# Gather pacing on the GpSimd queue and additional PE warm-keeping matmuls around the second tile's embedding and MLP stages

A Trainium2 kernel in raw Bass, reviewed for correctness before it was run.

## The reference

~~~python
import numpy as np
import jax
import jax.numpy as jnp
def _softmax(x, axis=-1):
    return jax.nn.softmax(x, axis=axis)
def _gelu(x):
    return jax.nn.gelu(x, approximate=True)
def _silu(x):
    return jax.nn.silu(x)
def _sigmoid(x):
    return jax.nn.sigmoid(x)
def _layernorm(x, axis=-1, eps=1e-05):
    m = jnp.mean(x, axis=axis, keepdims=True)
    v = jnp.var(x, axis=axis, keepdims=True)
    return (x - m) / jnp.sqrt(v + eps)
def _scatter_add(tgt, idx, src, axis=0):
    return tgt.at[idx].add(src)
def _segment_sum(src, seg, n):
    return jax.ops.segment_sum(src, seg, n)
kernel_name = 'mk_rec_standalone_d1_rec_r8_ae1365'
def setup_inputs(seed: int=0):
    np.random.seed(seed)
    _w = jnp.asarray
    def _rec_inputs():
        import jax
        import jax.numpy as jnp
        _rk = jax.random.key(seed)
        r_interactions = jnp.stack([jax.random.randint(jax.random.fold_in(jax.random.fold_in(_rk, 1), 0), (2048,), 1, 9997, jnp.int32), jax.random.randint(jax.random.fold_in(jax.random.fold_in(_rk, 1), 1), (2048,), 7, 1250, jnp.int32)], axis=1)
        return r_interactions
    r_interactions = _rec_inputs()
    def _L0_rec_setup():
        import jax, jax.numpy as jnp
        import numpy as np
        NUM_USERS = 12500
        NUM_ITEMS = 1250
        USER_DIM = 32
        ITEM_DIM = 32
        H1 = 128
        H2 = 128
        BATCH = 512
        key = jax.random.key(seed)
        ks = jax.random.split(key, 10)
        interactions = jax.random.randint(ks[0], (BATCH, 2), 0, NUM_ITEMS, dtype=jnp.int64)
        users_emb_w = jax.random.normal(ks[1], (NUM_USERS, USER_DIM), dtype=jnp.float32)
        items_emb_w = jax.random.normal(ks[2], (NUM_ITEMS, ITEM_DIM), dtype=jnp.float32)
        d_in = USER_DIM + ITEM_DIM
        w1 = jax.random.normal(ks[3], (H1, d_in), dtype=jnp.float32) / np.sqrt(d_in)
        b1 = jnp.zeros((H1,), dtype=jnp.float32)
        w2 = jax.random.normal(ks[4], (H2, H1), dtype=jnp.float32) / np.sqrt(H1)
        b2 = jnp.zeros((H2,), dtype=jnp.float32)
        head_in = NUM_ITEMS + H2
        w_head = jax.random.normal(ks[5], (NUM_ITEMS, head_in), dtype=jnp.float32) / np.sqrt(head_in)
        b_head = jnp.zeros((NUM_ITEMS,), dtype=jnp.float32)
        return {'interactions': interactions, 'users_emb_w': users_emb_w, 'items_emb_w': items_emb_w, 'w1': w1, 'b1': b1, 'w2': w2, 'b2': b2, 'w_head': w_head, 'b_head': b_head}
    _L0_rec_all = _L0_rec_setup()
    _L0_rec_in = {k: v for k, v in _L0_rec_all.items() if k in ('users_emb_w', 'items_emb_w', 'w1', 'b1', 'w2', 'b2', 'w_head', 'b_head')}
    del _L0_rec_all
    return {'r_interactions': r_interactions, 'L0_rec_users_emb_w': _L0_rec_in['users_emb_w'], 'L0_rec_items_emb_w': _L0_rec_in['items_emb_w'], 'L0_rec_w1': _L0_rec_in['w1'], 'L0_rec_b1': _L0_rec_in['b1'], 'L0_rec_w2': _L0_rec_in['w2'], 'L0_rec_b2': _L0_rec_in['b2'], 'L0_rec_w_head': _L0_rec_in['w_head'], 'L0_rec_b_head': _L0_rec_in['b_head']}
def reference(r_interactions, L0_rec_users_emb_w, L0_rec_items_emb_w, L0_rec_w1, L0_rec_b1, L0_rec_w2, L0_rec_b2, L0_rec_w_head, L0_rec_b_head):
    import jax
    import jax.numpy as jnp
    def _L0_rec_ref(interactions, users_emb_w, items_emb_w, w1, b1, w2, b2, w_head, b_head):
        import jax, jax.numpy as jnp
        import numpy as np
        NUM_USERS = 12500
        NUM_ITEMS = 1250
        USER_DIM = 32
        ITEM_DIM = 32
        H1 = 128
        H2 = 128
        BATCH = 512
        users = interactions[:, 0]
        items = interactions[:, 1]
        all_embed = jnp.concatenate([users_emb_w[users], items_emb_w[items]], axis=1)
        h = jax.nn.relu(all_embed @ w1.T + b1)
        h = jax.nn.relu(h @ w2.T + b2)
        cross = jax.nn.one_hot(items, NUM_ITEMS, dtype=h.dtype)
        head_in = jnp.concatenate([cross, h], axis=1)
        return jax.nn.sigmoid(head_in @ w_head.T + b_head)
    y = _L0_rec_ref(r_interactions, L0_rec_users_emb_w, L0_rec_items_emb_w, L0_rec_w1, L0_rec_b1, L0_rec_w2, L0_rec_b2, L0_rec_w_head, L0_rec_b_head)
    return y
_drawn_inputs = setup_inputs
def setup_inputs(seed=0):
    import zlib
    import numpy as np
    out = dict(_drawn_inputs(seed))
    spreads = {'L0_rec_b1': (0.0, 0.8), 'L0_rec_b2': (0.0, 0.762), 'L0_rec_b_head': (0.0, 0.1)}
    factors = {}
    for name, (base, spread) in spreads.items():
        noise = np.random.default_rng([zlib.crc32(name.encode()), seed]).standard_normal(out[name].shape)
        drawn = base * np.exp(spread * noise) if base else spread * noise
        out[name] = jnp.asarray(drawn.astype(out[name].dtype))
    for name, factor in factors.items():
        out[name] = (out[name] * factor).astype(out[name].dtype)
    return out
~~~

## The kernel before

This version passed the check below.

~~~python
from contextlib import ExitStack
import concourse.bass as bass
from concourse import mybir
P = 128
BANK = 512
SLOTS = 2
IN_FLIGHT = 4
LEAD = 5
EARLY = 6
WARM = 3
WARM_SHORT = (4, 3)
HALVED = tuple(range(1, 14))
STORED_WHOLE = (9, 10, 11)
ITEM_FIRST = 2
ALU = mybir.AluOpType
ACT = mybir.ActivationFunctionType
F32 = mybir.dt.float32
F32R = mybir.dt.float32r
I32 = mybir.dt.int32
def rec_head_kernel(nc, pairs, user_rows, item_rows, w1T, b1, w2T, b2, w_hiddenT, b_head, out):
    B = pairs.shape[0]
    UD = user_rows.shape[1]
    K1, H1 = w1T.shape
    H2, N = w_hiddenT.shape
    ID = K1 - UD
    ITEM_ROW = ID + N
    ROW = UD + ITEM_ROW
    TILES = B // P
    LAST = TILES - 1
    LO_ROW = 32
    chunks = [(c, min(BANK, N - c)) for c in range(0, N, BANK)]
    halves = [(0, N // 2), (N // 2, N - N // 2)]
    BANKS = len(chunks)
    parts = [halves if t in HALVED else chunks for t in range(TILES)]
    stores = [[(0, N)] if t in STORED_WHOLE else parts[t] for t in range(TILES)]
    def parts_until(t):
        return sum(len(p) for p in parts[:t + 1])
    def banks_until(t):
        return sum(BANKS for u in range(t + 1) if u not in HALVED)
    assert B % P == 0 and H1 == P and H2 == P and 2 * K1 == P and item_rows.shape[1] == ITEM_ROW
    assert TILES > IN_FLIGHT and LAST % 2 == 1 and EARLY % SLOTS == 0
    assert all(parts_until(t) == 2 * t + 3 for t in range(LAST - 1))
    pairs_v = pairs.rearrange("(p t) c -> p (t c)", p=P)
    out_v = out.rearrange("(p t) n -> p (t n)", p=P)
    bias_v = b_head.rearrange("(a n) -> a n", a=1)
    with ExitStack() as ctx:
        def sb(name, shape, dt):
            return ctx.enter_context(nc.sbuf_tensor(name, shape, dt))
        def psum(name, shape, dt):
            return ctx.enter_context(nc.psum_tensor(name, shape, dt))
        def sem(name):
            return ctx.enter_context(nc.semaphore(name))
        rows = sb("rows", [P, TILES * ROW], F32)
        idx = sb("idx", [P, TILES * 2], I32)
        ident = sb("ident", [P, P], F32)
        w1T_f = sb("w1T_f", [2 * K1, H1], F32)
        w1T_hi = sb("w1T_hi", [2 * K1, H1], F32R)
        w1T_lo = sb("w1T_lo", [2 * K1, H1], F32R)
        w2T_sb = sb("w2T_sb", [H1, H2], F32)
        b12_rows = sb("b12_rows", [2, P], F32)
        b12_sb = sb("b12_sb", [P, 2], F32)
        w_hid_f = sb("w_hid_f", [H2, N], F32)
        w_hid_hi = sb("w_hid_hi", [H2, N], F32R)
        w_hid_lo = sb("w_hid_lo", [H2, N], F32R)
        bias_f = sb("bias_f", [LO_ROW + 1, N], F32)
        bias_hi = sb("bias_hi", [LO_ROW + 1, N], F32R)
        bias_parts = sb("bias_parts", [P, N], F32R)
        bias_sel = sb("bias_sel", [P, P], F32R)
        warm = sb("warm", [P, 1], F32)
        warm_pe = sb("warm_pe", [P, BANK], F32)
        emb = sb("emb", [P, 2 * K1], F32)
        embT = sb("embT", [2 * K1, P], F32R)
        h1T = sb("h1T", [H1, P], F32)
        h2T_f = sb("h2T_f", [H2, P], F32)
        h2T_hi = [sb(f"h2T_hi{s}", [H2, P], F32R) for s in range(SLOTS)]
        h2T_lo = [sb(f"h2T_lo{s}", [H2, P], F32R) for s in range(SLOTS)]
        acc = [psum(f"acc{s}", [P, BANKS * BANK], F32) for s in range(SLOTS)]
        ps_x = psum("ps_x", [P, BANK], F32)
        ps_h = psum("ps_h", [P, BANK], F32)
        s_idx = sem("s_idx")
        s_w1 = sem("s_w1")
        s_w2 = sem("s_w2")
        s_b12 = sem("s_b12")
        s_b12_T = sem("s_b12_T")
        s_b12_sb = sem("s_b12_sb")
        s_hidden = sem("s_hidden")
        s_bhead = sem("s_bhead")
        s_rows = [sem(f"s_rows{t}") for t in range(TILES)]
        s_zero = sem("s_zero")
        s_ident = sem("s_ident")
        s_const = sem("s_const")
        s_warm_pe = sem("s_warm_pe")
        s_hid_hi = sem("s_hid_hi")
        s_hid_f = sem("s_hid_f")
        s_hid_lo = sem("s_hid_lo")
        s_bias_hi = sem("s_bias_hi")
        s_bias_hi_row = sem("s_bias_hi_row")
        s_bias_lo_row = sem("s_bias_lo_row")
        s_w1_parts = sem("s_w1_parts")
        s_emb_hi = sem("s_emb_hi")
        s_emb = sem("s_emb")
        s_xT = sem("s_xT")
        s_embT = sem("s_embT")
        s_l1 = sem("s_l1")
        s_h1 = sem("s_h1")
        s_l2 = sem("s_l2")
        s_h2_hi = sem("s_h2_hi")
        s_h2 = sem("s_h2")
        s_h2_lo = sem("s_h2_lo")
        s_acc = sem("s_acc")
        s_sum = sem("s_sum")
        s_prob = sem("s_prob")
        s_out = sem("s_out")
        s_bank_acc = sem("s_bank_acc")
        def second_layer(t):
            return (ps_x if t == 0 else ps_h)[:, P:2 * P]
        def embedding(t):
            return rows[:, t * ROW:t * ROW + K1]
        def logits(t, c=0, n=N):
            return rows[:, t * ROW + K1 + c:t * ROW + K1 + c + n]
        block = ctx.enter_context(nc.Block())
        @block.sync
        def _(sp):
            sp.dma_start(idx[:], pairs_v).then_inc(s_idx, 16)
            sp.dma_start(w_hid_f[:], w_hiddenT).then_inc(s_hidden, 16)
            for half in range(2):
                sp.dma_start(w1T_f[half * K1:(half + 1) * K1, :], w1T).then_inc(s_w1, 16)
            sp.dma_start(w2T_sb[:], w2T).then_inc(s_w2, 16)
            for t in range(TILES):
                for i, (c, n) in enumerate(stores[t][:-1] if t == LAST else stores[t]):
                    sp.wait_ge(s_prob, parts_until(t) if t in STORED_WHOLE else parts_until(t - 1) + i + 1)
                    sp.dma_start(out_v[:, t * N + c:t * N + c + n], logits(t, c, n)).then_inc(s_out, 16)
            sp.wait_ge(s_out, 16 * sum(len(s) for s in stores))
        @block.gpsimd
        def _(pool):
            pool.wait_ge(s_zero, 1)
            nc.gpsimd.affine_select(out=ident[:], in_=ident[:], compare_op=ALU.not_equal, fill=1.0, base=0,
                                    pattern=[[-1, P]], channel_multiplier=1).then_inc(s_ident, 1)
            pool.wait_ge(s_idx, 16)
            def item_gather(t):
                if t >= LEAD:
                    pool.wait_ge(s_embT, t - LEAD + 1)
                elif t >= IN_FLIGHT:
                    pool.wait_ge(s_rows[t - IN_FLIGHT], 32)
                at = t * ROW
                nc.gpsimd.indirect_dma_start(
                    out=rows[:, at + UD:at + ROW], out_offset=None, in_=item_rows,
                    in_offset=bass.IndirectOffsetOnAxis(ap=idx[:, 2 * t + 1:2 * t + 2], axis=0),
                ).then_inc(s_rows[t], 16)
            def user_gather(t):
                at = t * ROW
                nc.gpsimd.indirect_dma_start(
                    out=rows[:, at:at + UD], out_offset=None, in_=user_rows,
                    in_offset=bass.IndirectOffsetOnAxis(ap=idx[:, 2 * t:2 * t + 1], axis=0),
                ).then_inc(s_rows[t], 16)
            for t in range(TILES):
                if t < ITEM_FIRST:
                    item_gather(t)
                if t + 1 >= ITEM_FIRST and t < LAST:
                    item_gather(t + 1)
                user_gather(t)
        @block.vector
        def _(dve):
            nc.vector.memset(ident[:], 0.0).then_inc(s_zero, 1)
            nc.vector.memset(warm_pe[:], 0.0).then_inc(s_warm_pe, 1)
            nc.vector.memset(warm[:], 0.0).then_inc(s_const, 1)
            nc.vector.memset(bias_sel[:].bitcast(F32), 0.0).then_inc(s_const, 1)
            nc.vector.memset(bias_parts[:].bitcast(F32), 0.0).then_inc(s_const, 1)
            dve.wait_ge(s_const, 3)
            nc.vector.memset(bias_sel[0:1, :].bitcast(F32), 1.0).then_inc(s_const, 1)
            nc.vector.memset(bias_sel[LO_ROW:LO_ROW + 1, :].bitcast(F32), 1.0).then_inc(s_const, 1)
            dve.wait_ge(s_bhead, 32)
            nc.vector.tensor_copy(bias_hi[LO_ROW:LO_ROW + 1, :], bias_f[LO_ROW:LO_ROW + 1, :]).then_inc(s_bias_hi, 1)
            dve.wait_ge(s_bias_hi, 1)
            nc.vector.tensor_tensor(bias_parts[LO_ROW:LO_ROW + 1, :], bias_f[LO_ROW:LO_ROW + 1, :],
                                    bias_hi[LO_ROW:LO_ROW + 1, :].bitcast(F32),
                                    ALU.subtract).then_inc(s_bias_lo_row, 1)
            dve.wait_ge(s_b12_T, 1)
            nc.vector.tensor_copy(b12_sb[:], ps_h[:, 0:2]).then_inc(s_b12_sb, 1)
            dve.wait_ge(s_w1, 32)
            nc.vector.tensor_copy(w1T_hi[:], w1T_f[:]).then_inc(s_w1_parts, 1)
            dve.wait_ge(s_w1_parts, 1)
            nc.vector.tensor_tensor(w1T_lo[:], w1T_f[:], w1T_hi[:].bitcast(F32), ALU.subtract).then_inc(s_w1_parts, 1)
            def split_hidden(i):
                c, n = chunks[i]
                dve.wait_ge(s_hid_hi, i + 1)
                dve.wait_ge(s_hid_f, i + 1)
                nc.vector.tensor_tensor(w_hid_lo[:, c:c + n], acc[1][:, c:c + n], w_hid_hi[:, c:c + n].bitcast(F32),
                                        ALU.subtract).then_inc(s_hid_lo, 1)
            def split_emb(t):
                dve.wait_ge(s_rows[t], 32)
                if t >= 1:
                    dve.wait_ge(s_xT, t)
                nc.vector.tensor_copy(emb[:, 0:K1].bitcast(F32R), embedding(t)).then_inc(s_emb_hi, 1)
                dve.wait_ge(s_emb_hi, t + 1)
                nc.vector.tensor_tensor(emb[:, K1:2 * K1], embedding(t), emb[:, 0:K1], ALU.subtract).then_inc(s_emb, 1)
            def copy_embT(t):
                dve.wait_ge(s_xT, t + 1)
                nc.vector.tensor_copy(embT[:], ps_x[:, 0:P]).then_inc(s_embT, 1)
            def split_h2(t):
                dve.wait_ge(s_h2, t + 1)
                nc.vector.tensor_tensor(h2T_lo[t % SLOTS][:], h2T_f[:], h2T_hi[t % SLOTS][:].bitcast(F32),
                                        ALU.subtract).then_inc(s_h2_lo, 1)
            def add_rows(t):
                for i in range(len(parts[t])):
                    add_part(t, i)
            def add_part(t, i):
                c, n = parts[t][i]
                if t in HALVED:
                    dve.wait_ge(s_acc, t)
                else:
                    dve.wait_ge(s_bank_acc, banks_until(t - 1) + i + 1)
                nc.vector.tensor_tensor(logits(t, c, n), acc[t % SLOTS][:, c:c + n], logits(t, c, n),
                                        ALU.add).then_inc(s_sum, 1)
            split_hidden(0)
            split_emb(0)
            copy_embT(0)
            split_hidden(1)
            split_hidden(2)
            split_h2(0)
            add_part(0, 0)
            split_emb(1)
            add_part(0, 1)
            copy_embT(1)
            add_part(0, 2)
            split_emb(2)
            copy_embT(2)
            split_h2(1)
            split_emb(3)
            copy_embT(3)
            for t in range(2, EARLY):
                add_part(t - 1, 0)
                split_h2(t)
                add_part(t - 1, 1)
                split_emb(t + 2)
                copy_embT(t + 2)
            for t in range(EARLY, LAST - 1):
                add_part(t - 1, 0)
                split_h2(t)
                split_emb(t + 2)
                add_part(t - 1, 1)
                copy_embT(t + 2)
            add_part(LAST - 2, 0)
            split_h2(LAST - 1)
            add_part(LAST - 2, 1)
            split_h2(LAST)
            add_rows(LAST - 1)
            add_rows(LAST)
        @block.scalar
        def _(act):
            act.dma_start(bias_f[LO_ROW:LO_ROW + 1, :], bias_v).then_inc(s_bhead, 16)
            act.dma_start(bias_f[0:1, :], bias_v).then_inc(s_bhead, 16)
            act.dma_start(b12_rows[0:1, :], b1.rearrange("(a p) -> a p", a=1)).then_inc(s_b12, 16)
            act.dma_start(b12_rows[1:2, :], b2.rearrange("(a p) -> a p", a=1)).then_inc(s_b12, 16)
            act.wait_ge(s_const, 1)
            nc.scalar.activation(warm[:], warm[:], ACT.Sigmoid)
            act.wait_ge(s_const, 3)
            act.wait_ge(s_bhead, 32)
            nc.scalar.activation(bias_parts[0:1, :], bias_f[0:1, :], ACT.Copy).then_inc(s_bias_hi_row, 1)
            act.wait_ge(s_hidden, 16)
            for c, n in chunks:
                nc.scalar.activation(w_hid_hi[:, c:c + n], w_hid_f[:, c:c + n], ACT.Copy).then_inc(s_hid_hi, 1)
                nc.scalar.activation(acc[1][:, c:c + n], w_hid_f[:, c:c + n], ACT.Copy).then_inc(s_hid_f, 1)
            def relu_1(t):
                act.wait_ge(s_l1, t + 1)
                nc.scalar.activation(h1T[:], ps_h[:, 0:P], ACT.Relu, bias=b12_sb[:, 0:1]).then_inc(s_h1, 1)
            def relu_2(t):
                act.wait_ge(s_l2, t + 1)
                nc.scalar.activation(h2T_hi[t % SLOTS][:], second_layer(t), ACT.Relu,
                                     bias=b12_sb[:, 1:2]).then_inc(s_h2_hi, 1)
                if t >= 1:
                    act.wait_ge(s_h2_lo, t)
                nc.scalar.activation(h2T_f[:], second_layer(t), ACT.Relu, bias=b12_sb[:, 1:2]).then_inc(s_h2, 1)
            def sigmoid(t, i):
                c, n = parts[t][i]
                act.wait_ge(s_sum, parts_until(t - 1) + i + 1)
                nc.scalar.activation(logits(t, c, n), logits(t, c, n), ACT.Sigmoid).then_inc(s_prob, 1)
            act.wait_ge(s_b12_sb, 1)
            relu_1(0)
            relu_2(0)
            sigmoid(0, 0)
            sigmoid(0, 1)
            relu_1(1)
            sigmoid(0, 2)
            relu_2(1)
            relu_1(2)
            relu_2(2)
            for t in range(2, LAST):
                relu_1(t + 1)
                sigmoid(t - 1, 0)
                relu_2(t + 1)
                sigmoid(t - 1, 1)
            for t in range(LAST - 1, TILES):
                for i in range(len(parts[t])):
                    sigmoid(t, i)
            c, n = parts[LAST][-1]
            act.wait_ge(s_prob, parts_until(LAST))
            act.dma_start(out_v[:, LAST * N + c:LAST * N + c + n], logits(LAST, c, n)).then_inc(s_out, 16)
        @block.tensor
        def _(pe):
            def transpose(t):
                pe.wait_ge(s_emb, t + 1)
                nc.tensor.transpose(ps_x[:, 0:P], emb[:], ident[:]).then_inc(s_xT, 1)
            def layer_1(t):
                pe.wait_ge(s_embT, t + 1)
                nc.tensor.matmul(ps_h[:, 0:P], w1T_hi[:], embT[:], start=True, stop=False)
                nc.tensor.matmul(ps_h[:, 0:P], w1T_lo[:], embT[:], start=False, stop=True).then_inc(s_l1, 1)
            def next_layer_1(t):
                pe.wait_ge(s_h2, t)
                layer_1(t)
            def layer_2(t, sums=second_layer(1)):
                pe.wait_ge(s_h1, t + 1)
                nc.tensor.matmul(sums, w2T_sb[:], h1T[:], start=True, stop=True).then_inc(s_l2, 1)
            def one_pass(s, h, w, first, end, banks=chunks):
                for c, n in banks:
                    last = nc.tensor.matmul(acc[s][:, c:c + n], h, w[:, c:c + n], start=first, stop=end)
                return last
            def bias_pass(t, banks=chunks):
                if t == 1:
                    pe.wait_ge(s_hid_lo, BANKS)
                one_pass(t, bias_sel[:], bias_parts, True, False, banks)
            def hi_pass(t, s):
                pe.wait_ge(s_h2_hi, t + 1)
                one_pass(s, h2T_hi[s][:], w_hid_hi, False, False)
            def hi_lo_pass(s):
                one_pass(s, h2T_hi[s][:], w_hid_lo, False, False)
            def lo_pass(t, s):
                pe.wait_ge(s_h2_lo, t + 1)
                one_pass(s, h2T_lo[s][:], w_hid_hi, False, True).then_inc(s_acc, 1)
            def bank_bias(t, i):
                s = t % SLOTS
                c, n = chunks[i]
                pe.wait_ge(s_sum, parts_until(t - SLOTS))
                nc.tensor.matmul(acc[s][:, c:c + n], bias_sel[:], bias_parts[:, c:c + n], start=True, stop=False)
            def bank_hi(t, i):
                s = t % SLOTS
                c, n = chunks[i]
                pe.wait_ge(s_h2_hi, t + 1)
                nc.tensor.matmul(acc[s][:, c:c + n], h2T_hi[s][:], w_hid_hi[:, c:c + n], start=False, stop=False)
                if t == 0:
                    pe.wait_ge(s_hid_lo, i + 1)
                nc.tensor.matmul(acc[s][:, c:c + n], h2T_hi[s][:], w_hid_lo[:, c:c + n], start=False, stop=False)
            def bank_lo(t, i):
                s = t % SLOTS
                c, n = chunks[i]
                pe.wait_ge(s_h2_lo, t + 1)
                nc.tensor.matmul(acc[s][:, c:c + n], h2T_lo[s][:], w_hid_hi[:, c:c + n],
                                 start=False, stop=True).then_inc(s_bank_acc, 1)
            def bank_head(t, i):
                if t >= SLOTS:
                    bank_bias(t, i)
                bank_hi(t, i)
                bank_lo(t, i)
            def warm_up(count, cols):
                for _ in range(count):
                    nc.tensor.matmul(acc[0][:, 0:cols], warm_pe[:, 0:P], warm_pe[:, 0:cols], start=True, stop=True)
            pe.wait_ge(s_warm_pe, 1)
            warm_up(WARM, BANK)
            pe.wait_ge(s_ident, 1)
            pe.wait_ge(s_b12, 32)
            nc.tensor.transpose(ps_h[:, 0:2], b12_rows[:], ident[0:2, 0:2]).then_inc(s_b12_T, 1)
            for bank, count in enumerate(WARM_SHORT):
                pe.wait_ge(s_hid_hi, bank + 1)
                warm_up(count, P)
            transpose(0)
            warm_up(3, P)
            pe.wait_ge(s_w1_parts, 2)
            layer_1(0)
            pe.wait_ge(s_const, 5)
            pe.wait_ge(s_bias_hi_row, 1)
            pe.wait_ge(s_bias_lo_row, 1)
            bias_pass(0)
            pe.wait_ge(s_w2, 16)
            layer_2(0, second_layer(0))
            bias_pass(1)
            bank_hi(0, 0)
            bank_hi(0, 1)
            bank_lo(0, 0)
            bank_hi(0, 2)
            bank_lo(0, 1)
            bank_lo(0, 2)
            pe.wait_ge(s_h2, 1)
            transpose(1)
            layer_1(1)
            layer_2(1)
            pe.wait_ge(s_sum, parts_until(0))
            one_pass(0, bias_sel[:], bias_parts, True, False)
            transpose(2)
            hi_pass(1, 1)
            next_layer_1(2)
            hi_lo_pass(1)
            layer_2(2)
            transpose(3)
            lo_pass(1, 1)
            for t in range(2, EARLY):
                s = t % SLOTS
                if t > 2:
                    pe.wait_ge(s_sum, parts_until(t - SLOTS))
                    one_pass(s, bias_sel[:], bias_parts, True, False)
                next_layer_1(t + 1)
                hi_pass(t, s)
                hi_lo_pass(s)
                layer_2(t + 1)
                lo_pass(t, s)
                transpose(t + 2)
            with pe.Fori(EARLY // 2, LAST // 2) as i:
                for s in range(SLOTS):
                    t = 2 * i + s
                    pe.wait_ge(s_sum, 4 * i + (2 * s - 1))
                    one_pass(s, bias_sel[:], bias_parts, True, False)
                    next_layer_1(t + 1)
                    hi_pass(t, s)
                    hi_lo_pass(s)
                    layer_2(t + 1)
                    transpose(t + 2)
                    lo_pass(t, s)
            bank_bias(LAST - 1, 0)
            next_layer_1(LAST)
            bank_hi(LAST - 1, 0)
            layer_2(LAST)
            bank_lo(LAST - 1, 0)
            bank_head(LAST - 1, 1)
            bank_head(LAST - 1, 2)
            bank_head(LAST, 0)
            bank_head(LAST, 1)
            bank_head(LAST, 2)
def kernel(r_interactions, L0_rec_users_emb_w, L0_rec_items_emb_w, L0_rec_w1, L0_rec_b1, L0_rec_w2, L0_rec_b2,
           L0_rec_w_head, L0_rec_b_head):
    import numpy as np
    import concourse.bacc as bacc
    from concourse.bass_utils import run_bass_kernel_spmd
    n_items = L0_rec_w_head.shape[0]
    head = np.asarray(L0_rec_w_head)
    arrays = {
        "pairs": np.asarray(r_interactions),
        "user_rows": np.asarray(L0_rec_users_emb_w),
        "item_rows": np.concatenate([np.asarray(L0_rec_items_emb_w), head[:, :n_items].T], axis=1),
        "w1T": np.asarray(L0_rec_w1).T,
        "b1": np.asarray(L0_rec_b1),
        "w2T": np.asarray(L0_rec_w2).T,
        "b2": np.asarray(L0_rec_b2),
        "w_hiddenT": head[:, n_items:].T,
        "b_head": np.asarray(L0_rec_b_head),
    }
    arrays = {name: np.ascontiguousarray(a) for name, a in arrays.items()}
    nc = bacc.Bacc("TRN2", target_bir_lowering=False, num_devices=1)
    args = [nc.dram_tensor(name, a.shape, mybir.dt.from_np(a.dtype), kind="ExternalInput").ap()
            for name, a in arrays.items()]
    args.append(nc.dram_tensor("probs", (r_interactions.shape[0], n_items), F32, kind="ExternalOutput").ap())
    rec_head_kernel(nc, *args)
    r = run_bass_kernel_spmd(nc, [arrays], core_ids=[0])
    return r.results[0]["probs"]
~~~

## The change

The change re-paces the row gathers. From tile 4 on, every item gather waits on consumed embeddings, with a lead of 4 for the early tiles and 5 afterwards, and the last two tiles issue their item gather next to their own user gather. It also keeps the PE array's clock from dropping during tile 1's serial chain of transpose, layer 1 and layer 2. To do so it issues short zero matmuls into an unused column range of `ps_x` while the PE would otherwise wait on the Vector and Scalar engines.

~~~diff
--- before.py
+++ after.py
@@ -3,16 +3,17 @@
 from concourse import mybir
 P = 128
 BANK = 512
 SLOTS = 2
-IN_FLIGHT = 4
+FIRST_LEAD = 4
 LEAD = 5
 EARLY = 6
 WARM = 3
 WARM_SHORT = (4, 3)
 HALVED = tuple(range(1, 14))
 STORED_WHOLE = (9, 10, 11)
 ITEM_FIRST = 2
+ITEM_LAST = 14
 ALU = mybir.AluOpType
 ACT = mybir.ActivationFunctionType
 F32 = mybir.dt.float32
 F32R = mybir.dt.float32r
@@ -37,9 +38,9 @@
         return sum(len(p) for p in parts[:t + 1])
     def banks_until(t):
         return sum(BANKS for u in range(t + 1) if u not in HALVED)
     assert B % P == 0 and H1 == P and H2 == P and 2 * K1 == P and item_rows.shape[1] == ITEM_ROW
-    assert TILES > IN_FLIGHT and LAST % 2 == 1 and EARLY % SLOTS == 0
+    assert TILES > LEAD > FIRST_LEAD and LAST % 2 == 1 and EARLY % SLOTS == 0
     assert all(parts_until(t) == 2 * t + 3 for t in range(LAST - 1))
     pairs_v = pairs.rearrange("(p t) c -> p (t c)", p=P)
     out_v = out.rearrange("(p t) n -> p (t n)", p=P)
     bias_v = b_head.rearrange("(a n) -> a n", a=1)
@@ -137,12 +138,10 @@
             nc.gpsimd.affine_select(out=ident[:], in_=ident[:], compare_op=ALU.not_equal, fill=1.0, base=0,
                                     pattern=[[-1, P]], channel_multiplier=1).then_inc(s_ident, 1)
             pool.wait_ge(s_idx, 16)
             def item_gather(t):
-                if t >= LEAD:
-                    pool.wait_ge(s_embT, t - LEAD + 1)
-                elif t >= IN_FLIGHT:
-                    pool.wait_ge(s_rows[t - IN_FLIGHT], 32)
+                if t >= FIRST_LEAD:
+                    pool.wait_ge(s_embT, t + 1 - (FIRST_LEAD if t < EARLY + 1 else LEAD))
                 at = t * ROW
                 nc.gpsimd.indirect_dma_start(
                     out=rows[:, at + UD:at + ROW], out_offset=None, in_=item_rows,
                     in_offset=bass.IndirectOffsetOnAxis(ap=idx[:, 2 * t + 1:2 * t + 2], axis=0),
@@ -153,11 +152,11 @@
                     out=rows[:, at:at + UD], out_offset=None, in_=user_rows,
                     in_offset=bass.IndirectOffsetOnAxis(ap=idx[:, 2 * t:2 * t + 1], axis=0),
                 ).then_inc(s_rows[t], 16)
             for t in range(TILES):
-                if t < ITEM_FIRST:
+                if t < ITEM_FIRST or t >= ITEM_LAST:
                     item_gather(t)
-                if t + 1 >= ITEM_FIRST and t < LAST:
+                if ITEM_FIRST <= t + 1 < ITEM_LAST:
                     item_gather(t + 1)
                 user_gather(t)
         @block.vector
         def _(dve):
@@ -353,8 +352,11 @@
                 bank_lo(t, i)
             def warm_up(count, cols):
                 for _ in range(count):
                     nc.tensor.matmul(acc[0][:, 0:cols], warm_pe[:, 0:P], warm_pe[:, 0:cols], start=True, stop=True)
+            def stay_warm(count):
+                for _ in range(count):
+                    nc.tensor.matmul(ps_x[:, 2 * P:3 * P], warm_pe[:, 0:P], warm_pe[:, 0:P], start=True, stop=True)
             pe.wait_ge(s_warm_pe, 1)
             warm_up(WARM, BANK)
             pe.wait_ge(s_ident, 1)
             pe.wait_ge(s_b12, 32)
@@ -379,10 +381,13 @@
             bank_hi(0, 2)
             bank_lo(0, 1)
             bank_lo(0, 2)
             pe.wait_ge(s_h2, 1)
+            stay_warm(3)
             transpose(1)
+            stay_warm(4)
             layer_1(1)
+            stay_warm(3)
             layer_2(1)
             pe.wait_ge(s_sum, parts_until(0))
             one_pass(0, bias_sel[:], bias_parts, True, False)
             transpose(2)
~~~

## The check

The check is the build for the chip, then a run in the instruction-level simulator with its race detector on. The run must end, and the outputs must be finite and agree with the reference within bounds. The ways it can end:

A. it passes
B. a data race: two accesses to the same memory (SBUF, PSUM or DRAM) that nothing orders, a PSUM bank conflict among them
C. a semaphore race: a wait that different increments can meet, or an increment or clear that is not ordered with a wait and can change what the wait sees
D. deadlock or hang: instructions wait on each other for ever, whether the build finds the cycle, the simulator stops, or the run times out
E. NaN or inf turns up in an output or on the way
F. wrong values: finite, but they differ from the reference by more than the check allows
G. a read of memory that was never written or still holds another tile's data, or an access out of bounds
H. the build refuses the kernel: no space, an operand or instruction that the hardware rules do not allow, or a check of the builder such as low-precision accumulation
I. the chip stops the program with an error

## The review, before the run

**PSUM bank of `ps_x` (highest risk).** `acc[0]` and `acc[1]` take three banks each. `ps_x` and `ps_h` take one each, so all eight are used. `stay_warm` writes `ps_x[:, 2 * P:3 * P]`. Those columns are never read, but they lie in the same 2 KiB bank and the same partitions as two live regions:
- `ps_x[:, 0:P]`, written by the transposes and read by DVE in `copy_embT`;
- `ps_x[:, P:2*P]`, which is `second_layer(0)`, read by ACT in `relu_2(0)`.

The Trainium skill's PSUM page says two engines must be kept apart by bank and quadrant. Disjoint columns do not help.

The three call sites:

1. `stay_warm(3)` before `transpose(1)`. `pe.wait_ge(s_h2, 1)` shows that both reads of `relu_2(0)` are over. `layer_1(0)` already waited for `s_embT >= 1`, so `copy_embT(0)` is over. Safe.
2. `stay_warm(4)` after `transpose(1)`. The transpose raises `s_xT` to 2. That releases DVE's `dve.wait_ge(s_xT, t + 1)` and `tensor_copy(embT[:], ps_x[:, 0:P])`. The PE goes straight into four writes of the same bank with no wait between. The next PE wait is `s_embT >= 2` inside `layer_1(1)`, which comes after the four matmuls. Nothing orders these writes with the DVE read in either direction.
3. `stay_warm(3)` after `layer_1(1)`. The PE has passed `s_embT >= 2`, so the copy is over. `relu_1(1)` reads `ps_h`, and the next reader of `ps_x` needs `transpose(2)`, which is later on the PE. Safe.

DVE's program order puts `add_part(0, 1)` between `split_emb(1)` and `copy_embT(1)`. That may delay the copy by roughly (120 + 512)/0.96 ≈ 660 ns, but it is not a semaphore. The transpose itself starts only after `split_emb(1)`, so the warm matmuls probably land around the copy.

The older code separates banks, not only bytes. `next_layer_1` waits on `s_h2` although `layer_1` writes columns 0:P and `relu_2` reads P:2P. `transpose(1)` likewise waits for `s_h2 >= 1`. Site 2 breaks that discipline.

**Written bits.** `start=True` in `stay_warm` clears the bits of the `ps_x` bank. No open accumulation group lives there: transposes and `layer_2(0)` are single matmuls. The data of `transpose(1)` is kept, so the values in the copy do not depend on the bits.

**Gather coverage.** Items 0 and 1 go in their own trips, items 2 to 13 in trips 1 to 12, and items 14 and 15 in their own trips. Trip 13 issues only the user gather. Each tile gets exactly two increments of 16 on `s_rows[t]`, matching the wait for 32.

**Gather waits.**
- Items 4, 5 and 6 wait for `s_embT` of 1, 2 and 3.
- Items 7 and 8 wait for 3 and 4, and item 15 for 11.
- Item 5 needs tile 1, fully issued in trip 1. Item 6 needs tile 2, fully issued in trip 2. Item 15 needs tile 10.

No cycle through DVE or PE appears: `transpose(2)` waits for `s_sum >= 3`, which needs only tiles 0 and 1. Every wait is at least as strict as before. `s_embT` is raised only by DVE, in order.

**Buffers.** Each tile has its own range of `rows`, so a delayed gather overwrites nothing live. `warm_pe` is zeroed before `pe.wait_ge(s_warm_pe, 1)` and never rewritten.

**Shapes and build.** `warm_pe[:, 0:P]` against itself gives 128×128 fp32 into columns 256:384 of a 512-column bank. This is the same operand form as `warm_up`. `IN_FLIGHT` has no remaining use, and the new assertion holds with 16 > 5 > 4.

**Numerics.** No output operand changes in value. Only the bank collision could corrupt `embT`.

Least trusted place: `stay_warm(4)` between `transpose(1)` and `layer_1(1)`. The remaining chance of a pass rests on the detector comparing bytes rather than banks.

A 0.13, B 0.79, C 0.01, D 0.02, E 0.01, F 0.02, G 0.01, H 0.005, I 0.005

Forecast: B

## The result

The version failed with a data race.

~~~text
PsumBankConflict: PSUM bank conflict (core 0): DVE READ(ps_x) and the earlier PE WRITE(ps_x) both use PSUM bank 6, partitions 0-31, and nothing orders them: the earlier instruction is PE instruction #41 and engine DVE is only synchronized with PE instructions through #37. Two engines may not access one 2048-byte PSUM bank within the same 32-partition quadrant at the same time, reads included and whether or not their bytes overlap (here partitions 0-127 on PE and 0-127 on DVE): the bank is one single-ported RAM per partition and the hardware does not arbitrate. On trn2 the NEFF runs to completion and NRT reports TRAINIUM_NC_ERROR_TYPE_PSUM_COLLISION (NRT_EXEC_COMPLETED_WITH_ERR, code 1004), a colliding read can return corrupted data and a colliding Activation or DVE write is mostly dropped; measured for every pairing of a PE write, an Activation read or write and a DVE read or write in one block, clean across quadrants and across banks. Order the two with a semaphore wait, or put them on different banks. (neuron-cc's scheduler fences such pairs, in a pass concourse does not run; Tile serializes the accesses to each PSUM bank.)
Prior Instruction I-730 :  PE Matmult out=[dt.float32@ps_x_set+256:[[512, 128], [1, 128]]] in=[dt.float32@warm_pe_set:[[512, 128], [1, 128]], dt.float32@warm_pe_set:[[512, 128], [1, 128]]] start_tensor_calc=True stop_tensor_calc=True tile_size=(128, 128) tile_position=(0, 0) 
Current Instruction I-282 : DVE TensorCopy wait:S[s_xT]>=2 out=[dt.float32r@embT_set:[[128, 128], [1, 128]]] in=[dt.float32@ps_x_set:[[512, 128], [1, 128]]]  update:S[s_embT]++1
~~~

## The repair

A later version passed the same check. Against the failing version:

~~~diff
--- before.py
+++ after.py
@@ -355,7 +355,7 @@
                     nc.tensor.matmul(acc[0][:, 0:cols], warm_pe[:, 0:P], warm_pe[:, 0:cols], start=True, stop=True)
             def stay_warm(count):
                 for _ in range(count):
-                    nc.tensor.matmul(ps_x[:, 2 * P:3 * P], warm_pe[:, 0:P], warm_pe[:, 0:P], start=True, stop=True)
+                    nc.tensor.matmul(acc[1][:, 0:P], warm_pe[:, 0:P], warm_pe[:, 0:P], start=False, stop=False)
             pe.wait_ge(s_warm_pe, 1)
             warm_up(WARM, BANK)
             pe.wait_ge(s_ident, 1)
~~~

## Why

**The fault.** The helper added to the PE stream writes into a bank that DVE also reads:

`nc.tensor.matmul(ps_x[:, 2 * P:3 * P], warm_pe[:, 0:P], warm_pe[:, 0:P], start=True, stop=True)`

Its second call stands between `transpose(1)` and `layer_1(1)`, as `stay_warm(4)`. Columns 256:384 of `ps_x` are read by nobody. They still share one 2 KiB bank, on all 128 partitions, with columns 0:128, which `copy_embT` reads.

**Order of events.**
1. `transpose(1)` writes `ps_x[:, 0:P]` and raises `s_xT` to 2.
2. DVE's `copy_embT(1)` waits for exactly that (`wait:S[s_xT]>=2` in the message) and may then read `ps_x`.
3. The PE goes straight on to four matmuls into the same bank.
4. The PE's next wait is `pe.wait_ge(s_embT, t + 1)` in `layer_1(1)`, after the fourth matmul.

So the four writes are not ordered before the DVE read, because no semaphore is raised after them that the read waits on. They are not ordered after it either, because the PE has not yet waited for `s_embT >= 2`.

**The numbers in the message.** Counting PE compute instructions from 1, waits left out:

| Instructions | Numbers |
|---|---|
| `warm_up(WARM, BANK)` | 1–3 |
| `b12_rows` transpose | 4 |
| `WARM_SHORT` loop, 4 + 3 | 5–11 |
| `transpose(0)` | 12 |
| `warm_up(3, P)` | 13–15 |
| `layer_1(0)` | 16–17 |
| `bias_pass(0)` | 18–20 |
| `layer_2(0)` | 21 |
| `bias_pass(1)` | 22–24 |
| tile 0's `bank_hi` and `bank_lo` calls | 25–33 |
| `stay_warm(3)` | 34–36 |
| `transpose(1)` | 37 |
| `stay_warm(4)` | 38–41 |

"Synchronized with PE instructions through #37" is therefore `transpose(1)`, and #41 is the fourth warm matmul. Bank 6 also fits: `acc[0]` and `acc[1]` take three banks each, and `ps_x` comes next.

**The other two calls.** By the code they are ordered. The first (34–36) lies before #37, and `copy_embT(0)` and `relu_2(0)` were over by `s_embT >= 1` and `s_h2 >= 1`. The third follows the `s_embT >= 2` wait, and the next reader of `ps_x` waits for `transpose(2)`, later on the PE.

**The repair.** One line changes: the target becomes `acc[1][:, 0:P]` and the flags become `start=False, stop=False`.
- The new target removes the conflict. At all three calls the first bank of `acc[1]` belongs to the PE alone. ACT's copies into it and DVE's `split_hidden` reads were finished before `bias_pass(1)` by `pe.wait_ge(s_hid_lo, BANKS)`. Its next reader is `add_part(1, 0)`, which waits for `s_acc >= 1`, raised at the end of `lo_pass(1, 1)`. This is a cure, not a way round the checker.
- The new flags are what keep the values right. `bias_pass(1)` has already opened tile 1's group there, so its written bits are set. A matmul of `warm_pe`, which is all zeros, without `start` adds zero. With `start=True` it would replace the bias in columns 0:128 and clear the bits of the rest of the bank, so that the next pass would overwrite the bias there (not run).

The gather changes (`FIRST_LEAD`, `ITEM_LAST`, the new `s_embT` waits) stay as they were in the version that passes, so they have nothing to do with the failure.

**Not settled.** No run shows a version that keeps `ps_x` and adds a wait for `s_embT >= 2` before `stay_warm(4)`. By the code that would order the pair, but the four matmuls would then no longer fill the wait for the copy. Nothing shows whether the matmuls warm the clock as intended.

## On a chip

Yes, whenever any of the four matmuls and the DVE copy access the bank at the same time: the Trainium skill's page "PSUM — Partial Sum Buffer" says that a TensorE write and a VectorE read in one bank and quadrant, even at disjoint columns, raise `PSUM_COLLISION` (status 1004) and that the reads mostly return wrong data. Here that could be a corrupted `embT` feeding tile 1's first layer. How often the two would overlap in this kernel is not shown.

## The review in hindsight

The review named the cause, the call site and the letter. The deciding step was to list the three `stay_warm` calls separately and ask of each which PE wait stands between it and the DVE or ACT accesses to the bank. At the second it found: "The next PE wait is `s_embT >= 2` inside `layer_1(1)`, which comes after the four matmuls." The message agrees with this: DVE is synchronized through the transpose and not through the fourth warm matmul after it.

It also did not accept unused columns as safety, and pointed to `next_layer_1` as evidence that the earlier version kept engines apart by bank. Its doubt about a detector that compares bytes is answered by the message: "whether or not their bytes overlap".

The estimate of how long `add_part(0, 1)` delays the copy was not needed. With no semaphore between the two accesses, their timing does not decide the verdict. Its clearance of the gather waits is borne out by the passing version, which keeps them unchanged.

## What to carry to other kernels

When filler matmuls are added to keep the PE busy, treat their output as a real PSUM write and ask which engines may touch that bank and quadrant meanwhile; unused columns are not enough. A matmul issued after a semaphore-raising instruction is not covered by that semaphore, so check what stands between it and the reader just released. If the filler goes into a bank the PE already owns with an open accumulation group, onto columns that the group has already written, it must add zero and must not carry the start flag, since that clears the written bits of the whole bank in the quadrants it writes.
